# A change to a kernel

A Trainium2 kernel in raw Bass. Each change is traced through the code before it is run; then its result is given, and at the end why.

## The kernel

This version passes the check below.

~~~python
from contextlib import ExitStack
import concourse.bass as bass
from concourse import mybir
F32 = mybir.dt.float32
F32R = mybir.dt.float32r
I32 = mybir.dt.int32
ALU = mybir.AluOpType
ACTF = mybir.ActivationFunctionType
AX = mybir.AxisListType
def autoint(nc, X, table, WQ, WK, WV, WR, W1, b1, W2, b2, W3, b3, Wlin, out):
    BATCH, F = X.shape
    VOCAB = table.shape[0] // F
    D = table.shape[1]
    L = WQ.shape[0]
    H = 2
    DH = D // H
    N1, N2 = W1.shape[1], W2.shape[1]
    TB = 128
    TILES = BATCH // TB
    NP = TB // 2
    UP = 8
    C = UP * F
    UL = NP // UP
    NU = L * UL
    TOTAL = TILES * NU
    XC = NP * F
    FC = (F + 1) // 2
    LASTW = (F - 2 * (FC - 1)) * D
    BK = 4
    NB = FC // BK
    HF = H * F
    FOLDS = (F - 1).bit_length()
    KR = 64 + F
    W = 512
    KC = N1 // 128
    G = UP
    SR = 256
    YR = HF + D
    VS = 3
    PS = 2
    XS = 5
    EXP_AT, PV_AT, NEW_AT = 1, 2, 3
    LEAD = 2
    STEPS = TOTAL + NEW_AT + 1
    L1_AT = (NB + 1) // 2
    H1T_AT = NU - 3
    L1_STEPS = H1T_AT - L1_AT
    L1_TWICE = FC - L1_STEPS
    L2_AT = H1T_AT + 1
    ctx = ExitStack()
    with ctx:
        def sb(name, shape, dt=F32):
            return ctx.enter_context(nc.sbuf_tensor(name, shape, dt))
        def bank(name):
            return ctx.enter_context(nc.psum_tensor(name, [128, W], F32))
        def sem(name):
            return ctx.enter_context(nc.semaphore(name))
        ident = sb("ident", [128, 128])
        ones_c = sb("ones_c", [128, 1])
        w_hi = sb("w_hi", [128, L, 3 * 128], F32R)
        w_lo = sb("w_lo", [128, L, 3 * 128], F32R)
        w1 = sb("w1", [128, FC, N1])
        w2 = sb("w2", [128, KC, N2])
        b1_b = sb("b1_b", [128, N1])
        b2_b = sb("b2_b", [128, N2])
        w3_b = sb("w3_b", [128, N2])
        b3_b = sb("b3_b", [128, 1])
        wl_in = sb("wl_in", [F, 2, D])
        wl = sb("wl", [128, F])
        idx_in = sb("idx_in", [128, TILES, F], I32)
        f_off = sb("f_off", [128, F], I32)
        idx_t = sb("idx_t", [128, F], I32)
        emb = sb("emb", [128, F * D])
        embT = sb("embT", [128, 2, FC, TB])
        xs = sb("xs", [128, L + 1, XC])
        x_hi = sb("x_hi", [128, XS, C], F32R)
        x_lo = sb("x_lo", [128, XS, C], F32R)
        w_all = embT[:, 1].rearrange("q c b -> q (c b)")[:, 0:L * (3 * 128 + D)].rearrange("q (l c) -> q l c", l=L)
        yv = sb("yv", [128, L, UP, YR])
        v_sb = sb("v_sb", [KR, VS, H, G, DH])
        v_x = sb("v_x", [KR, VS, G, DH])
        mx = sb("mx", [KR, G, H])
        sd = sb("sd", [KR, G, H, F])
        pe_sb = sb("pe_sb", [KR, G, H, F])
        den = sb("den", [KR, G, H])
        rd = sb("rd", [KR, G, H])
        pn = sb("pn", [KR, PS, G, H, 64])
        pt = sb("pt", [KR, G, 2, F])
        red = sb("red", [128, TILES * NP])
        w_in = red[0:D, 0:2 * L * D].rearrange("q (k d) -> q k d", d=D)
        wT = red[0:D, 2 * L * D:4 * L * D].rearrange("q (k d) -> q k d", d=D)
        h1 = sb("h1", [128, N1])
        h1T = sb("h1T", [128, KC, 128])
        h2 = sb("h2", [128, N2])
        h2w = sb("h2w", [128, N2])
        dnn = sb("dnn", [128, TILES])
        att_o = sb("att_o", [128, TILES])
        dnn_o = sb("dnn_o", [128, TILES])
        tot = sb("tot", [128, TILES])
        y_out = sb("y_out", [TILES, 128])
        X0, X1, Ob, Mb = (bank(n) for n in ("X0", "X1", "Ob", "Mb"))
        XB = [X0, X1]
        SV = ctx.enter_context(nc.psum_tensor("SV", [128, 4 * W], F32))
        sv_regions = SV[0:KR, :].rearrange("q (g w) -> q g w", w=SR)
        sv_scores = sv_regions[:, :, 0:HF].rearrange("q g (h f) -> q g h f", f=F)
        sv_values = sv_regions[:, :, HF:HF + D].rearrange("q g (h c) -> q h g c", c=DH)
        ld_w = sem("ld_w")
        ld_i = sem("ld_i")
        ld_d = sem("ld_d")
        pre_pool = sem("pre_pool")
        pre_dve = sem("pre_dve")
        pre_pe = sem("pre_pe")
        weights_ready = sem("weights_ready")
        idx_ready = sem("idx_ready")
        idx_copied = sem("idx_copied")
        gathered = sem("gathered")
        first_gathered = [sem(f"first_gathered{k}") for k in range(NB)]
        tr_ps = sem("tr_ps")
        embT_ready = sem("embT_ready")
        shuffled = sem("shuffled")
        l1_ps = sem("l1_ps")
        h1_ready = sem("h1_ready")
        h1T_ps = sem("h1T_ps")
        h1T_ready = sem("h1T_ready")
        l2_ps = sem("l2_ps")
        h2_ready = sem("h2_ready")
        h2w_ready = sem("h2w_ready")
        lin_step = sem("lin_step")
        red_done = sem("red_done")
        red_last = sem("red_last")
        dchain = sem("dchain")
        xh_ready = sem("xh_ready")
        xl_ready = sem("xl_ready")
        y_ps = sem("y_ps")
        y_ready = sem("y_ready")
        sv_ps = sem("sv_ps")
        v_ready = sem("v_ready")
        v_moved = [sem(f"v_moved{k}") for k in range(VS)]
        mx_ready = sem("mx_ready")
        sd_ready = sem("sd_ready")
        e_ready = sem("e_ready")
        den_ready = sem("den_ready")
        rd_ready = sem("rd_ready")
        pn_ready = sem("pn_ready")
        t_ps = sem("t_ps")
        pt_ready = sem("pt_ready")
        o_ps = sem("o_ps")
        x_new = sem("x_new")
        fin_pe = sem("fin_pe")
        fin_dve = sem("fin_dve")
        fin_act = sem("fin_act")
        stored = sem("stored")
        LD_W = 16 * (2 + 2 * L + 2 * L + 2)
        LD_D = 16 * 7
        block = ctx.enter_context(nc.Block())
        def half(tile, j):
            return tile[:, j * (G // 2):(j + 1) * (G // 2)].rearrange("q g h f -> q (g h f)")
        def layer_of(u):
            return (u % NU) // UL
        def tile_step(s):
            return s // NU, s % NU
        def layer_cols(u):
            return slice((u % UL) * C, (u % UL + 1) * C)
        def x_pair(u, e, p):
            at = (u % UL) * C + p * F
            return xs[64 * e:64 * e + D, layer_of(u), at:at + F]
        def at_least(eng, semaphore, value):
            if value > 0:
                eng.wait_ge(semaphore, value)
        @block.sync
        def _(sp):
            sp.dma_start(idx_in[:], X.rearrange("(t p) f -> p t f", p=TB)).then_inc(ld_i, 16)
            sp.dma_start(w_in[:, 0:L, :], WQ.rearrange("l d c -> d l c")).then_inc(ld_w, 16)
            sp.dma_start(w_in[:, L:2 * L, :], WK.rearrange("l d c -> d l c")).then_inc(ld_w, 16)
            sp.wait_ge(pre_pool, 1)
            for l in range(L):
                for e in range(2):
                    lo = 64 * e
                    sp.dma_start(w_all[lo:lo + D, l, 256 + lo:256 + lo + D], WR[l]).then_inc(ld_w, 16)
                    sp.dma_start(w_all[lo:lo + D, l, 384:384 + D], WV[l]).then_inc(ld_w, 16)
            for e in range(2):
                sp.dma_start(wl_in[:, e, :], Wlin.rearrange("(f d) o -> f (d o)", f=F)).then_inc(ld_w, 16)
            sp.dma_start(w1[:, 0:FC - 1, :],
                         W1[0:(FC - 1) * 128, :].rearrange("(c p) n -> p c n", p=128)).then_inc(ld_d, 16)
            sp.dma_start(w1[0:LASTW, FC - 1, :], W1[(FC - 1) * 128:, :]).then_inc(ld_d, 16)
            sp.dma_start(w2[:], W2.rearrange("(c p) n -> p c n", p=128)).then_inc(ld_d, 16)
            sp.dma_start(b1_b[:], b1[None, :].to_broadcast([128, N1])).then_inc(ld_d, 16)
            sp.dma_start(b2_b[:], b2[None, :].to_broadcast([128, N2])).then_inc(ld_d, 16)
            sp.dma_start(w3_b[:], W3.rearrange("n o -> o n").to_broadcast([128, N2])).then_inc(ld_d, 16)
            sp.dma_start(b3_b[:], b3[None, :].to_broadcast([128, 1])).then_inc(ld_d, 16)
            for u in range(TOTAL):
                sp.wait_ge(v_ready, u + 1)
                for b in range(2):
                    lo, hi = 64 * b, 64 * (1 - b)
                    sp.dma_start(v_x[hi:hi + F, u % VS, :, :], v_sb[lo:lo + F, u % VS, 1 - b, :, :]).then_inc(v_moved[u % VS], 16)
            sp.wait_ge(fin_act, 1)
            sp.dma_start(out.rearrange("(t p) o -> t (p o)", p=128), y_out[:]).then_inc(stored, 16)
            sp.wait_ge(stored, 16)
        def shuffle(eng, t, k, e, odd):
            n = BK - 1 if odd and k == NB - 1 else BK
            src = embT[64 * odd:64 * odd + D, t % 2, k * BK:k * BK + n, NP * e:NP * (e + 1)]
            dst = xs[64 * e:64 * e + D, 0, :].rearrange("q (p f) -> q f p", f=F)
            f0 = 2 * BK * k + odd
            return eng.tensor_copy(dst[:, f0:f0 + 2 * (n - 1) + 1:2, :], src)
        @block.gpsimd
        def _(pool):
            nc.gpsimd.memset(w_all, 0.0).then_inc(pre_pool, 1)
            nc.gpsimd.iota(f_off[:], pattern=[[VOCAB, F]], base=0, channel_multiplier=0).then_inc(pre_pool, 1)
            nc.gpsimd.memset(ident[:], 0.0).then_inc(pre_pool, 1)
            pool.wait_ge(pre_pool, 3)
            nc.gpsimd.affine_select(out=ident[:], in_=ident[:], compare_op=ALU.not_equal, fill=1.0, base=0,
                                    pattern=[[-1, 128]], channel_multiplier=1).then_inc(pre_pool, 1)
            nc.gpsimd.memset(pn[:], 0.0).then_inc(pre_pool, 1)
            def gather(t):
                for f in range(F):
                    done = gathered if t else first_gathered[f // (2 * BK)]
                    nc.gpsimd.indirect_dma_start(
                        out=emb[:, f * D:(f + 1) * D], out_offset=None, in_=table,
                        in_offset=bass.IndirectOffsetOnAxis(ap=idx_t[:, f:f + 1], axis=0),
                    ).then_inc(done, 16)
            def gather_for(t):
                at_least(pool, tr_ps, t * NB)
                if t > 1:
                    pool.wait_ge(shuffled, t * NB * 4)
                nc.gpsimd.tensor_copy(idx_t[:], idx_in[:, t, :]).then_inc(idx_copied, 1)
                pool.wait_ge(idx_copied, t + 1)
                gather(t)
            def shuffle_for(t):
                for k in range(NB):
                    pool.wait_ge(embT_ready, t * NB + k + 1)
                    if k == 0:
                        at_least(pool, red_done, (t - 1) * UL)
                        pool.wait_ge(sv_ps, 2 * ((t - 1) * NU + UL))
                        pool.wait_ge(xl_ready, (t - 1) * NU + UL)
                    for e in range(2):
                        for odd in range(2):
                            at_least(pool, shuffled, t * NB * 4 + k * 4 + e * 2 + odd)
                            shuffle(nc.gpsimd, t, k, e, odd).then_inc(shuffled, 1)
            def lin(t, k):
                n_steps = (t * UL + k) * FOLDS
                pool.wait_ge(x_new, t * NU + (L - 1) * UL + k + 1)
                pool.wait_ge(shuffled, min(t + 2, TILES) * NB * 4)
                at_least(pool, red_done, t * UL + k)
                prod = xs[:, L, k * C:(k + 1) * C].rearrange("p (n f) -> p n f", f=F)
                nc.gpsimd.tensor_tensor(prod, prod, wl[:, None, :].to_broadcast([128, UP, F]),
                                        ALU.mult).then_inc(lin_step, 1)
                n, done = F, 1
                while n > 1:
                    half = (n + 1) // 2
                    pool.wait_ge(lin_step, n_steps + done)
                    at = t * NP + k * UP
                    dst = red[:, at:at + UP] if n == 2 else prod[:, :, 0:n - half]
                    a, b = prod[:, :, 0:n - half], prod[:, :, half:n]
                    if n == 2:
                        a, b = a.rearrange("p n o -> p (n o)"), b.rearrange("p n o -> p (n o)")
                    nc.gpsimd.tensor_tensor(dst, a, b, ALU.add).then_inc(red_done if n == 2 else lin_step, 1)
                    n, done = half, done + 1
            pool.wait_ge(idx_ready, 1)
            gather_for(0)
            gather_for(1)
            for t in range(TILES):
                if t + 1 < TILES:
                    shuffle_for(t + 1)
                if t + 2 < TILES:
                    gather_for(t + 2)
                for k in range(UL):
                    if t < TILES - 1 or k < UL - 1:
                        lin(t, k)
        @block.tensor
        def _(pe):
            pe.wait_ge(pre_pool, 5)
            pe.wait_ge(ld_w, LD_W)
            for k in range(2 * L):
                nc.tensor.transpose(X0[0:D, k * D:(k + 1) * D], w_in[:, k, :], ident[0:D, 0:D])
            nc.tensor.transpose(X1[0:128, 0:F], wl_in[:].rearrange("f e d -> f (e d)"),
                                ident[0:F, 0:F]).then_inc(pre_pe, 1)
            pe.wait_ge(pre_dve, 1)
            for l in range(L):
                for h in range(H):
                    for e in range(2):
                        last = nc.tensor.matmul([Ob, Mb][h][64 * e:64 * e + D, l * D:(l + 1) * D],
                                                wT[DH * h:DH * (h + 1), L + l, :],
                                                wT[DH * h:DH * (h + 1), l, :], start=True, stop=True)
            last.then_inc(pre_pe, 1)
            pe.wait_ge(weights_ready, 1)
            pe.wait_ge(ld_d, LD_D)
            def embedding(t, k):
                for c in range(BK):
                    n = k * BK + c
                    w = LASTW if n == FC - 1 else 128
                    last = nc.tensor.transpose(Mb[0:w, c * 128:(c + 1) * 128], emb[:, n * 128:n * 128 + w], ident[:])
                last.then_inc(tr_ps, 1)
            def next_embedding(t, k):
                if k == 0:
                    pe.wait_ge(gathered, (t + 1) * 16 * F)
                    at_least(pe, h2_ready, t)
                pe.wait_ge(embT_ready, (t + 1) * NB + k)
                embedding(t + 1, k)
            def dense(t, s):
                if s < L1_AT:
                    k = min(2 * s + 1, NB - 1)
                    if t + 1 < TILES:
                        next_embedding(t, k)
                elif s < H1T_AT:
                    i = s - L1_AT
                    if i == 0:
                        if t + 1 < TILES:
                            pe.wait_ge(embT_ready, (t + 2) * NB)
                        at_least(pe, h2_ready, t)
                    for n in ([2 * i, 2 * i + 1] if i < L1_TWICE else [i + L1_TWICE]):
                        w = LASTW if n == FC - 1 else 128
                        last = nc.tensor.matmul(Mb[:], embT[0:w, t % 2, n, :], w1[0:w, n, :],
                                                start=(n == 0), stop=(n == FC - 1))
                    if s == H1T_AT - 1:
                        last.then_inc(l1_ps, 1)
                elif s == H1T_AT:
                    pe.wait_ge(h1_ready, t + 1)
                    for c in range(KC):
                        last = nc.tensor.transpose(Mb[:, c * 128:(c + 1) * 128], h1[:, c * 128:(c + 1) * 128], ident[:])
                    last.then_inc(h1T_ps, 1)
                else:
                    pe.wait_ge(h1T_ready, t + 1)
                    for c in range((s - L2_AT) * (KC // 2), (s - L2_AT + 1) * (KC // 2)):
                        last = nc.tensor.matmul(Mb[:, 0:N2], h1T[:, c, :], w2[:, c, :], start=(c == 0), stop=(c == KC - 1))
                    if s == L2_AT + 1:
                        last.then_inc(l2_ps, 1)
            def product(out_ps, l, at, slot):
                nc.tensor.matmul(out_ps, w_hi[:, l, at:at + 128], x_lo[:, slot, :], start=True, stop=False)
                nc.tensor.matmul(out_ps, w_lo[:, l, at:at + 128], x_hi[:, slot, :], start=False, stop=False)
                return nc.tensor.matmul(out_ps, w_hi[:, l, at:at + 128], x_hi[:, slot, :], start=False, stop=True)
            def transposes(u, j):
                for g in range(G // 2):
                    last = nc.tensor.transpose(XB[j][0:KR, g * 128:g * 128 + KR],
                                               pn[:, u % PS, j * (G // 2) + g, :, :].rearrange("q h f -> q (h f)")[:, 0:KR],
                                               ident[0:KR, 0:KR])
                last.then_inc(t_ps, 1)
            def scores(u):
                l = layer_of(u)
                for j in range(2):
                    at_least(pe, sd_ready, 2 * (u - 1) + j + 1)
                    for pp in range(2):
                        for e, b in ((0, 0), (1, 1), (0, 1), (1, 0)):
                            p = 4 * j + 2 * pp + b
                            at = ((2 * j + e) * 2 + pp) * SR
                            last = nc.tensor.matmul(SV[64 * b:64 * b + F, at:at + YR], x_pair(u, e, p),
                                                    yv[64 * e:64 * e + D, l, p, :],
                                                    start=True, stop=True, skip_group_check=True)
                    last.then_inc(sv_ps, 1)
            def attended(u):
                pe.wait_ge(v_moved[u % VS], 32 * (u // VS + 1))
                for p in range(UP):
                    j, pp, b = p // 4, p % 4 // 2, p % 2
                    if p % 4 == 0:
                        pe.wait_ge(pt_ready, 2 * u + j + 1)
                    for e in range(2):
                        g = (2 * j + e) * 2 + pp
                        for h in range(H):
                            lo, po = 64 * h, 64 * e + DH * h
                            v = v_sb[lo:lo + F, u % VS, h, g, :] if b == h else v_x[lo:lo + F, u % VS, g, :]
                            last = nc.tensor.matmul(Ob[po:po + DH, p * F:(p + 1) * F], v, pt[lo:lo + F, g, b, :],
                                                    start=False, stop=True, skip_group_check=True)
                last.then_inc(o_ps, 1)
            for k in range(NB):
                pe.wait_ge(first_gathered[k], 16 * min(2 * BK, F - 2 * BK * k))
                at_least(pe, embT_ready, k)
                embedding(0, k)
            for s in range(STEPS):
                t, ts = tile_step(s)
                u = s - PV_AT
                if s < TOTAL:
                    if ts < NB // 2 and t + 1 < TILES:
                        next_embedding(t, 2 * ts)
                    pe.wait_ge(xl_ready, s + 1)
                    for h in range(H):
                        at_least(pe, pt_ready, 2 * (u - 1) + h + 1)
                        product(XB[h][:, 0:C], layer_of(s), h * 128, s % XS).then_inc(y_ps, 1)
                    dense(t, ts)
                if 0 <= u < TOTAL:
                    at_least(pe, x_new, u)
                    product(Ob[:, 0:C], layer_of(u), 256, u % XS)
                    pe.wait_ge(pn_ready, u + 1)
                    for j in range(2):
                        pe.wait_ge(y_ready, min(2 * s + j + 1, 2 * TOTAL))
                        transposes(u, j)
                if s < TOTAL:
                    pe.wait_ge(y_ready, 2 * s + 2)
                    scores(s)
                if 0 <= u < TOTAL:
                    attended(u)
            pe.wait_ge(red_done, TILES * UL - 1)
            pe.wait_ge(red_last, 1)
            for t in range(TILES):
                for e in range(2):
                    lo = 64 * e
                    last = nc.tensor.matmul(X0[lo:lo + NP, t:t + 1], red[lo:lo + D, t * NP:(t + 1) * NP],
                                            ones_c[lo:lo + D, :], start=True, stop=True)
            last.then_inc(fin_pe, 1)
            pe.wait_ge(fin_dve, 2)
            nc.tensor.transpose(X1[0:TILES, 0:128], tot[:], ident[:]).then_inc(fin_pe, 1)
        @block.scalar
        def _(act):
            def evacuate_embedding(t, k):
                act.wait_ge(tr_ps, t * NB + k + 1)
                n = BK - 1 if k == NB - 1 else BK
                last = nc.scalar.copy(embT[:, t % 2, k * BK:k * BK + n, :].rearrange("q c b -> q (c b)"), Mb[:, 0:n * 128])
                if n < BK:
                    last = nc.scalar.copy(embT[0:LASTW, t % 2, k * BK + n, :], Mb[0:LASTW, n * 128:])
                last.then_inc(embT_ready, 1)
            def split_high(u):
                if u % NU < UL:
                    act.wait_ge(shuffled, (u // NU + 1) * NB * 4)
                else:
                    act.wait_ge(x_new, u - UL + 1)
                at_least(act, o_ps, u - XS + 1)
                nc.scalar.copy(x_hi[:, u % XS, :], xs[:, layer_of(u), layer_cols(u)]).then_inc(xh_ready, 1)
            act.wait_ge(weights_ready, 1)
            for k in range(NB):
                evacuate_embedding(0, k)
            for u in range(LEAD):
                split_high(u)
            for s in range(STEPS):
                t, ts = tile_step(s)
                more = s < TOTAL and t + 1 < TILES
                u = s - NEW_AT
                if 0 <= u < TOTAL:
                    act.wait_ge(o_ps, u + 1)
                    if layer_of(u) == L - 1:
                        at_least(act, red_done, (u // NU - 1) * UL + u % UL + 1)
                    nc.scalar.activation(xs[:, layer_of(u) + 1, layer_cols(u)], Ob[:, 0:C], ACTF.Relu).then_inc(x_new, 1)
                if more and ts < NB // 2:
                    evacuate_embedding(t + 1, 2 * ts)
                if s < TOTAL:
                    at_least(act, sv_ps, 2 * s)
                    for h in range(H):
                        act.wait_ge(y_ps, 2 * s + h + 1)
                        nc.scalar.copy(yv[:, layer_of(s), :, h * F:(h + 1) * F],
                                       XB[h][:, 0:C].rearrange("q (p f) -> q p f", f=F)).then_inc(y_ready, 1)
                if more and ts < L1_AT:
                    evacuate_embedding(t + 1, min(2 * ts + 1, NB - 1))
                u = s - EXP_AT
                if 0 <= u < TOTAL:
                    at_least(act, pn_ready, u)
                    for j in range(2):
                        act.wait_ge(sd_ready, 2 * u + j + 1)
                        nc.scalar.activation(half(pe_sb, j), half(sd, j), ACTF.Exp).then_inc(e_ready, 1)
                if s + LEAD < TOTAL:
                    split_high(s + LEAD)
                if s < TOTAL and ts == H1T_AT:
                    act.wait_ge(h1T_ps, t + 1)
                    nc.scalar.activation(h1T[:].rearrange("q k b -> q (k b)"), Mb[:], ACTF.Relu).then_inc(h1T_ready, 1)
                u = s - PV_AT
                if 0 <= u < TOTAL:
                    at_least(act, o_ps, u)
                    for j in range(2):
                        act.wait_ge(t_ps, 2 * u + j + 1)
                        nc.scalar.copy(pt[:, j * (G // 2):(j + 1) * (G // 2), :, :].rearrange("q g b f -> q (g b) f"),
                                       XB[j][0:KR, :].rearrange("q (n f) -> q n f", f=64)[:, :, 0:F]).then_inc(pt_ready, 1)
            act.wait_ge(fin_pe, 2)
            nc.scalar.activation(y_out[:], X1[0:TILES, 0:128], ACTF.Sigmoid).then_inc(fin_act, 1)
        @block.vector
        def _(dve):
            nc.vector.memset(SV[:], 0.0)
            nc.vector.memset(ones_c[:], 1.0)
            dve.wait_ge(ld_i, 16)
            dve.wait_ge(pre_pool, 2)
            nc.vector.tensor_tensor(idx_in[:], idx_in[:],
                                    f_off[:, None, :].to_broadcast([128, TILES, F]), ALU.add).then_inc(idx_ready, 1)
            dve.wait_ge(pre_pe, 1)
            nc.vector.tensor_copy(wl[:], X1[:, 0:F])
            nc.vector.tensor_copy(red[0:D, 2 * L * D:4 * L * D], X0[0:D, 0:2 * L * D]).then_inc(pre_dve, 1)
            for l in range(L):
                nc.vector.tensor_copy(yv[:, l, :, HF:YR], w_all[:, l:l + 1, 384:384 + D].to_broadcast([128, UP, D]))
            dve.wait_ge(pre_pe, 2)
            for e in range(2):
                lo = 64 * e
                for h in range(H):
                    last = nc.vector.tensor_copy(
                        w_all[lo:lo + D, :, h * 128 + lo:h * 128 + lo + D],
                        [Ob, Mb][h][lo:lo + D, 0:L * D].rearrange("q (l d) -> q l d", l=L))
            last.then_inc(dchain, 1)
            dve.wait_ge(dchain, 1)
            nc.vector.tensor_copy(w_hi[:], w_all[:, :, 0:384]).then_inc(dchain, 1)
            dve.wait_ge(dchain, 2)
            nc.vector.tensor_tensor(w_lo[:], w_all[:, :, 0:384], w_hi[:], ALU.subtract).then_inc(weights_ready, 1)
            dve.wait_ge(ld_d, LD_D)
            def split_low(u):
                dve.wait_ge(xh_ready, u + 1)
                nc.vector.tensor_tensor(x_lo[:, u % XS, :], xs[:, layer_of(u), layer_cols(u)], x_hi[:, u % XS, :],
                                        ALU.subtract).then_inc(xl_ready, 1)
            for k in range(NB):
                dve.wait_ge(embT_ready, k + 1)
                for e in range(2):
                    for odd in range(2):
                        shuffle(nc.vector, 0, k, e, odd).then_inc(shuffled, 1)
            for u in range(LEAD):
                split_low(u)
            for s in range(TOTAL):
                t, ts = tile_step(s)
                at_least(dve, o_ps, s - VS + 1)
                for j in range(2):
                    gs = slice(j * (G // 2), (j + 1) * (G // 2))
                    dve.wait_ge(sv_ps, 2 * s + j + 1)
                    nc.vector.tensor_reduce(mx[:, gs, :], sv_scores[:, gs], AX.X, ALU.max).then_inc(mx_ready, 1)
                    copied = nc.vector.tensor_copy(v_sb[:, s % VS, :, gs, :], sv_values[:, :, gs])
                    if j == 1:
                        copied.then_inc(v_ready, 1)
                    dve.wait_ge(mx_ready, 2 * s + j + 1)
                    at_least(dve, e_ready, 2 * (s - 1) + j + 1)
                    nc.vector.tensor_tensor(sd[:, gs], sv_scores[:, gs],
                                            mx[:, gs, :, None].to_broadcast([KR, G // 2, H, F]),
                                            ALU.subtract).then_inc(sd_ready, 1)
                if s + LEAD < TOTAL:
                    split_low(s + LEAD)
                dve.wait_ge(e_ready, 2 * s + 2)
                nc.vector.tensor_reduce(den[:], pe_sb[:], AX.X, ALU.add).then_inc(den_ready, 1)
                dve.wait_ge(den_ready, s + 1)
                nc.vector.reciprocal(rd[:], den[:]).then_inc(rd_ready, 1)
                dve.wait_ge(rd_ready, s + 1)
                at_least(dve, t_ps, 2 * (s - PS + 1))
                nc.vector.tensor_tensor(pn[:, s % PS, :, :, 0:F], pe_sb[:], rd[:, :, :, None].to_broadcast([KR, G, H, F]),
                                        ALU.mult).then_inc(pn_ready, 1)
                if ts == H1T_AT - 2:
                    dve.wait_ge(l1_ps, t + 1)
                    nc.vector.tensor_tensor(h1[:], Mb[:], b1_b[:], ALU.add).then_inc(h1_ready, 1)
                if ts == L2_AT:
                    dve.wait_ge(l2_ps, t + 1)
                    nc.vector.tensor_tensor(h2[:], Mb[:, 0:N2], b2_b[:], ALU.add).then_inc(h2_ready, 1)
                if ts == L2_AT + 1:
                    dve.wait_ge(h2_ready, t + 1)
                    nc.vector.scalar_tensor_tensor(out=h2w[:], in0=h2[:], scalar=0.0, in1=w3_b[:],
                                                   op0=ALU.max, op1=ALU.mult).then_inc(h2w_ready, 1)
                    dve.wait_ge(h2w_ready, t + 1)
                    nc.vector.tensor_reduce(dnn[:, t:t + 1], h2w[:], AX.X, ALU.add)
            dve.wait_ge(x_new, TOTAL)
            prod = xs[:, L, XC - C:].rearrange("p (n f) -> p n f", f=F)
            nc.vector.tensor_tensor(prod, prod, wl[:, None, :].to_broadcast([128, UP, F]), ALU.mult).then_inc(dchain, 1)
            dve.wait_ge(dchain, 3)
            nc.vector.tensor_reduce(red[:, TILES * NP - UP:], prod, AX.X, ALU.add).then_inc(red_last, 1)
            dve.wait_ge(fin_pe, 1)
            nc.vector.tensor_scalar(att_o[:], X0[:, 0:TILES], 0.0, None, ALU.max)
            nc.vector.tensor_scalar(dnn_o[:], dnn[:], b3_b[:, 0:1], 0.0, ALU.add, ALU.max).then_inc(fin_dve, 1)
            dve.wait_ge(fin_dve, 1)
            nc.vector.tensor_tensor(tot[:], att_o[:], dnn_o[:], ALU.add).then_inc(fin_dve, 1)
_INS = ["r_X", "L0_rec_emb_table", "L0_rec_WQ", "L0_rec_WK", "L0_rec_WV", "L0_rec_WR", "L0_rec_W1", "L0_rec_b1",
        "L0_rec_W2", "L0_rec_b2", "L0_rec_W3", "L0_rec_b3", "L0_rec_Wlin"]
def kernel(**inputs):
    import numpy as np
    import concourse.bacc as bacc
    from concourse.bass_utils import run_bass_kernel_spmd
    nc = bacc.Bacc("TRN2", target_bir_lowering=False, num_devices=1)
    arrays, args = {}, []
    for name in _INS:
        a = np.ascontiguousarray(inputs[name])
        arrays[name] = a
        args.append(nc.dram_tensor(name, a.shape, mybir.dt.from_np(a.dtype), kind="ExternalInput").ap())
    out = nc.dram_tensor("y", (inputs["r_X"].shape[0], 1), F32, kind="ExternalOutput").ap()
    autoint(nc, *args, out)
    r = run_bass_kernel_spmd(nc, [arrays], core_ids=[0])
    return r.results[0]["y"]
~~~

## The check

Each version is built for the chip and then run in the instruction-level simulator with its race detector on. The run must end, and the outputs must be finite and agree with the reference within bounds. A version can fail by a data race, a semaphore race, a deadlock, NaN or inf, wrong values, a read of memory that it has not written, or a refusal by the build. The simulator fills memory that was never written with NaN and refuses most reads of bytes that still belong to an earlier tile.

## Change 1, to the kernel above

~~~diff
--- before.py
+++ after.py
@@ -28,11 +28,13 @@
     LASTW = (F - 2 * (FC - 1)) * D
     BK = 4
     NB = FC // BK
+    ER = 10
     HF = H * F
     FOLDS = (F - 1).bit_length()
     KR = 64 + F
     W = 512
     KC = N1 // 128
+    EAT = W - TB
     G = UP
     SR = 256
     YR = HF + D
@@ -42,11 +44,17 @@
     EXP_AT, PV_AT, NEW_AT = 1, 2, 3
     LEAD = 2
     STEPS = TOTAL + NEW_AT + 1
-    L1_AT = (NB + 1) // 2
-    H1T_AT = NU - 3
-    L1_STEPS = H1T_AT - L1_AT
-    L1_TWICE = FC - L1_STEPS
+    L1_STEPS = FC - 1
+    H1T_AT = L1_STEPS
     L2_AT = H1T_AT + 1
+    GAP = 2
+    def chunk_step(t, n):
+        return (t - 1) * NU + n - 3 if t > 1 else n + 1
+    def chunk_at(s):
+        t, n = ((s + 3) // NU + 1, (s + 3) % NU) if s > FC else (1, s - 1)
+        return (t, n) if 0 < t < TILES and 0 <= n < FC else None
+    def shuffle_step(t, k):
+        return max(chunk_step(t, BK * k + BK - 1) + 1, (t - 1) * NU + UL + 1 + k)
     ctx = ExitStack()
     with ctx:
         def sb(name, shape, dt=F32):
@@ -69,8 +77,8 @@
         wl = sb("wl", [128, F])
         idx_in = sb("idx_in", [128, TILES, F], I32)
         f_off = sb("f_off", [128, F], I32)
-        idx_t = sb("idx_t", [128, F], I32)
-        emb = sb("emb", [128, F * D])
+        idx_t = sb("idx_t", [128, 2, F], I32)
+        emb = sb("emb", [128, ER, 2 * D])
         embT = sb("embT", [128, 2, FC, TB])
         xs = sb("xs", [128, L + 1, XC])
         x_hi = sb("x_hi", [128, XS, C], F32R)
@@ -113,8 +121,9 @@
         weights_ready = sem("weights_ready")
         idx_ready = sem("idx_ready")
         idx_copied = sem("idx_copied")
-        gathered = sem("gathered")
-        first_gathered = [sem(f"first_gathered{k}") for k in range(NB)]
+        gathered = [sem(f"gathered{k}") for k in range(ER)]
+        first_tr_ps = sem("first_tr_ps")
+        first_embT = sem("first_embT")
         tr_ps = sem("tr_ps")
         embT_ready = sem("embT_ready")
         shuffled = sem("shuffled")
@@ -155,6 +164,11 @@
         block = ctx.enter_context(nc.Block())
         def half(tile, j):
             return tile[:, j * (G // 2):(j + 1) * (G // 2)].rearrange("q g h f -> q (g h f)")
+        def landed(t, n):
+            done = sum(16 * min(2, F - 2 * m) for m in range(n % ER, n + 1, ER))
+            return t * sum(16 * min(2, F - 2 * m) for m in range(n % ER, FC, ER)) + done
+        def chunk_count(t, n):
+            return (t - 1) * FC + n + 1
         def layer_of(u):
             return (u % NU) // UL
         def tile_step(s):
@@ -211,35 +225,31 @@
             nc.gpsimd.affine_select(out=ident[:], in_=ident[:], compare_op=ALU.not_equal, fill=1.0, base=0,
                                     pattern=[[-1, 128]], channel_multiplier=1).then_inc(pre_pool, 1)
             nc.gpsimd.memset(pn[:], 0.0).then_inc(pre_pool, 1)
-            def gather(t):
-                for f in range(F):
-                    done = gathered if t else first_gathered[f // (2 * BK)]
+            def gather(t, n):
+                if n == 0:
+                    nc.gpsimd.tensor_copy(idx_t[:, t % 2, :], idx_in[:, t, :]).then_inc(idx_copied, 1)
+                    pool.wait_ge(idx_copied, t + 1)
+                before = t * FC + n - ER
+                if 0 <= before < FC:
+                    pool.wait_ge(first_tr_ps, before // BK + 1)
+                elif before >= FC:
+                    pool.wait_ge(tr_ps, before - FC + 1)
+                for f in range(2 * n, min(2 * n + 2, F)):
                     nc.gpsimd.indirect_dma_start(
-                        out=emb[:, f * D:(f + 1) * D], out_offset=None, in_=table,
-                        in_offset=bass.IndirectOffsetOnAxis(ap=idx_t[:, f:f + 1], axis=0),
-                    ).then_inc(done, 16)
-            def gather_for(t):
-                at_least(pool, tr_ps, t * NB)
-                if t > 1:
-                    pool.wait_ge(shuffled, t * NB * 4)
-                nc.gpsimd.tensor_copy(idx_t[:], idx_in[:, t, :]).then_inc(idx_copied, 1)
-                pool.wait_ge(idx_copied, t + 1)
-                gather(t)
-            def shuffle_for(t):
-                for k in range(NB):
-                    pool.wait_ge(embT_ready, t * NB + k + 1)
-                    if k == 0:
-                        at_least(pool, red_done, (t - 1) * UL)
-                        pool.wait_ge(sv_ps, 2 * ((t - 1) * NU + UL))
-                        pool.wait_ge(xl_ready, (t - 1) * NU + UL)
-                    for e in range(2):
-                        for odd in range(2):
-                            at_least(pool, shuffled, t * NB * 4 + k * 4 + e * 2 + odd)
-                            shuffle(nc.gpsimd, t, k, e, odd).then_inc(shuffled, 1)
+                        out=emb[:, n % ER, f % 2 * D:(f % 2 + 1) * D], out_offset=None, in_=table,
+                        in_offset=bass.IndirectOffsetOnAxis(ap=idx_t[:, t % 2, f:f + 1], axis=0),
+                    ).then_inc(gathered[n % ER], 16)
+            def shuffle_for(t, k):
+                pool.wait_ge(embT_ready, (t - 1) * FC + BK * (k + 1))
+                pool.wait_ge(sv_ps, 2 * ((t - 1) * NU + UL))
+                pool.wait_ge(xl_ready, (t - 1) * NU + UL)
+                for e in range(2):
+                    for odd in range(2):
+                        pool.wait_ge(shuffled, t * NB * 4 + k * 4 + e * 2 + odd)
+                        shuffle(nc.gpsimd, t, k, e, odd).then_inc(shuffled, 1)
             def lin(t, k):
                 n_steps = (t * UL + k) * FOLDS
                 pool.wait_ge(x_new, t * NU + (L - 1) * UL + k + 1)
-                pool.wait_ge(shuffled, min(t + 2, TILES) * NB * 4)
                 at_least(pool, red_done, t * UL + k)
                 prod = xs[:, L, k * C:(k + 1) * C].rearrange("p (n f) -> p n f", f=F)
                 nc.gpsimd.tensor_tensor(prod, prod, wl[:, None, :].to_broadcast([128, UP, F]),
@@ -256,16 +266,22 @@
                     nc.gpsimd.tensor_tensor(dst, a, b, ALU.add).then_inc(red_done if n == 2 else lin_step, 1)
                     n, done = half, done + 1
             pool.wait_ge(idx_ready, 1)
-            gather_for(0)
-            gather_for(1)
-            for t in range(TILES):
-                if t + 1 < TILES:
-                    shuffle_for(t + 1)
-                if t + 2 < TILES:
-                    gather_for(t + 2)
-                for k in range(UL):
-                    if t < TILES - 1 or k < UL - 1:
-                        lin(t, k)
+            for n in range(FC):
+                gather(0, n)
+            for s in range(TOTAL):
+                t, ts = tile_step(s)
+                at_least(pool, sv_ps, 2 * s)
+                for ahead in range(s + GAP if s else 0, s + GAP + 1):
+                    if chunk_at(ahead):
+                        gather(*chunk_at(ahead))
+                for k in range(NB):
+                    if t + 1 < TILES and s == shuffle_step(t + 1, k):
+                        shuffle_for(t + 1, k)
+                unit = s - NEW_AT - 1
+                if unit >= 0 and layer_of(unit) == L - 1:
+                    lin(unit // NU, unit % UL)
+            for unit in range(TOTAL - NEW_AT - 1, TOTAL - 1):
+                lin(unit // NU, unit % UL)
         @block.tensor
         def _(pe):
             pe.wait_ge(pre_pool, 5)
@@ -284,41 +300,35 @@
             last.then_inc(pre_pe, 1)
             pe.wait_ge(weights_ready, 1)
             pe.wait_ge(ld_d, LD_D)
-            def embedding(t, k):
+            def first_embedding(k):
+                at_least(pe, first_embT, k)
                 for c in range(BK):
                     n = k * BK + c
                     w = LASTW if n == FC - 1 else 128
-                    last = nc.tensor.transpose(Mb[0:w, c * 128:(c + 1) * 128], emb[:, n * 128:n * 128 + w], ident[:])
-                last.then_inc(tr_ps, 1)
-            def next_embedding(t, k):
-                if k == 0:
-                    pe.wait_ge(gathered, (t + 1) * 16 * F)
-                    at_least(pe, h2_ready, t)
-                pe.wait_ge(embT_ready, (t + 1) * NB + k)
-                embedding(t + 1, k)
+                    pe.wait_ge(gathered[n % ER], landed(0, n))
+                    last = nc.tensor.transpose(Mb[0:w, c * 128:(c + 1) * 128], emb[:, n % ER, 0:w], ident[:])
+                last.then_inc(first_tr_ps, 1)
+            def embedding(t, n):
+                w = LASTW if n == FC - 1 else 128
+                pe.wait_ge(gathered[n % ER], landed(t, n))
+                at_least(pe, embT_ready, chunk_count(t, n) - 1)
+                nc.tensor.transpose(Ob[0:w, EAT:EAT + TB], emb[:, n % ER, 0:w], ident[:]).then_inc(tr_ps, 1)
             def dense(t, s):
-                if s < L1_AT:
-                    k = min(2 * s + 1, NB - 1)
-                    if t + 1 < TILES:
-                        next_embedding(t, k)
-                elif s < H1T_AT:
-                    i = s - L1_AT
-                    if i == 0:
-                        if t + 1 < TILES:
-                            pe.wait_ge(embT_ready, (t + 2) * NB)
+                if s < L1_STEPS:
+                    if s == 0:
                         at_least(pe, h2_ready, t)
-                    for n in ([2 * i, 2 * i + 1] if i < L1_TWICE else [i + L1_TWICE]):
+                    for n in ([0, 1] if s == 0 else [s + 1]):
                         w = LASTW if n == FC - 1 else 128
                         last = nc.tensor.matmul(Mb[:], embT[0:w, t % 2, n, :], w1[0:w, n, :],
                                                 start=(n == 0), stop=(n == FC - 1))
-                    if s == H1T_AT - 1:
+                    if s == L1_STEPS - 1:
                         last.then_inc(l1_ps, 1)
                 elif s == H1T_AT:
                     pe.wait_ge(h1_ready, t + 1)
                     for c in range(KC):
                         last = nc.tensor.transpose(Mb[:, c * 128:(c + 1) * 128], h1[:, c * 128:(c + 1) * 128], ident[:])
                     last.then_inc(h1T_ps, 1)
-                else:
+                elif s < L2_AT + 2:
                     pe.wait_ge(h1T_ready, t + 1)
                     for c in range((s - L2_AT) * (KC // 2), (s - L2_AT + 1) * (KC // 2)):
                         last = nc.tensor.matmul(Mb[:, 0:N2], h1T[:, c, :], w2[:, c, :], start=(c == 0), stop=(c == KC - 1))
@@ -361,15 +371,12 @@
                                                     start=False, stop=True, skip_group_check=True)
                 last.then_inc(o_ps, 1)
             for k in range(NB):
-                pe.wait_ge(first_gathered[k], 16 * min(2 * BK, F - 2 * BK * k))
-                at_least(pe, embT_ready, k)
-                embedding(0, k)
+                first_embedding(k)
+            pe.wait_ge(first_embT, NB)
             for s in range(STEPS):
                 t, ts = tile_step(s)
                 u = s - PV_AT
                 if s < TOTAL:
-                    if ts < NB // 2 and t + 1 < TILES:
-                        next_embedding(t, 2 * ts)
                     pe.wait_ge(xl_ready, s + 1)
                     for h in range(H):
                         at_least(pe, pt_ready, 2 * (u - 1) + h + 1)
@@ -377,7 +384,12 @@
                     dense(t, ts)
                 if 0 <= u < TOTAL:
                     at_least(pe, x_new, u)
+                    if chunk_at(s - 1):
+                        pe.wait_ge(embT_ready, chunk_count(*chunk_at(s - 1)))
                     product(Ob[:, 0:C], layer_of(u), 256, u % XS)
+                if chunk_at(s):
+                    embedding(*chunk_at(s))
+                if 0 <= u < TOTAL:
                     pe.wait_ge(pn_ready, u + 1)
                     for j in range(2):
                         pe.wait_ge(y_ready, min(2 * s + j + 1, 2 * TOTAL))
@@ -399,13 +411,17 @@
             nc.tensor.transpose(X1[0:TILES, 0:128], tot[:], ident[:]).then_inc(fin_pe, 1)
         @block.scalar
         def _(act):
-            def evacuate_embedding(t, k):
-                act.wait_ge(tr_ps, t * NB + k + 1)
+            def first_embedding(k):
+                act.wait_ge(first_tr_ps, k + 1)
                 n = BK - 1 if k == NB - 1 else BK
-                last = nc.scalar.copy(embT[:, t % 2, k * BK:k * BK + n, :].rearrange("q c b -> q (c b)"), Mb[:, 0:n * 128])
+                last = nc.scalar.copy(embT[:, 0, k * BK:k * BK + n, :].rearrange("q c b -> q (c b)"), Mb[:, 0:n * 128])
                 if n < BK:
-                    last = nc.scalar.copy(embT[0:LASTW, t % 2, k * BK + n, :], Mb[0:LASTW, n * 128:])
-                last.then_inc(embT_ready, 1)
+                    last = nc.scalar.copy(embT[0:LASTW, 0, k * BK + n, :], Mb[0:LASTW, n * 128:])
+                last.then_inc(first_embT, 1)
+            def evacuate_embedding(t, n):
+                w = LASTW if n == FC - 1 else 128
+                act.wait_ge(tr_ps, chunk_count(t, n))
+                nc.scalar.copy(embT[0:w, t % 2, n, :], Ob[0:w, EAT:EAT + TB]).then_inc(embT_ready, 1)
             def split_high(u):
                 if u % NU < UL:
                     act.wait_ge(shuffled, (u // NU + 1) * NB * 4)
@@ -415,28 +431,25 @@
                 nc.scalar.copy(x_hi[:, u % XS, :], xs[:, layer_of(u), layer_cols(u)]).then_inc(xh_ready, 1)
             act.wait_ge(weights_ready, 1)
             for k in range(NB):
-                evacuate_embedding(0, k)
+                first_embedding(k)
             for u in range(LEAD):
                 split_high(u)
             for s in range(STEPS):
                 t, ts = tile_step(s)
-                more = s < TOTAL and t + 1 < TILES
                 u = s - NEW_AT
                 if 0 <= u < TOTAL:
                     act.wait_ge(o_ps, u + 1)
                     if layer_of(u) == L - 1:
                         at_least(act, red_done, (u // NU - 1) * UL + u % UL + 1)
                     nc.scalar.activation(xs[:, layer_of(u) + 1, layer_cols(u)], Ob[:, 0:C], ACTF.Relu).then_inc(x_new, 1)
-                if more and ts < NB // 2:
-                    evacuate_embedding(t + 1, 2 * ts)
+                if chunk_at(s - 1):
+                    evacuate_embedding(*chunk_at(s - 1))
                 if s < TOTAL:
                     at_least(act, sv_ps, 2 * s)
                     for h in range(H):
                         act.wait_ge(y_ps, 2 * s + h + 1)
                         nc.scalar.copy(yv[:, layer_of(s), :, h * F:(h + 1) * F],
                                        XB[h][:, 0:C].rearrange("q (p f) -> q p f", f=F)).then_inc(y_ready, 1)
-                if more and ts < L1_AT:
-                    evacuate_embedding(t + 1, min(2 * ts + 1, NB - 1))
                 u = s - EXP_AT
                 if 0 <= u < TOTAL:
                     at_least(act, pn_ready, u)
@@ -488,7 +501,7 @@
                 nc.vector.tensor_tensor(x_lo[:, u % XS, :], xs[:, layer_of(u), layer_cols(u)], x_hi[:, u % XS, :],
                                         ALU.subtract).then_inc(xl_ready, 1)
             for k in range(NB):
-                dve.wait_ge(embT_ready, k + 1)
+                dve.wait_ge(first_embT, k + 1)
                 for e in range(2):
                     for odd in range(2):
                         shuffle(nc.vector, 0, k, e, odd).then_inc(shuffled, 1)
~~~

### Trace

**Step 1. Hunks in order.**
- Constants: `ER = 10`, `EAT = W - TB`, a new `L1_STEPS`/`H1T_AT`, `GAP`, `chunk_step`, `chunk_at`, `shuffle_step`.
- Buffers: `idx_t` gets two slots and `emb` becomes a ring of ten chunks.
- Semaphores: `gathered` becomes a list; `first_tr_ps` and `first_embT` are added; `first_gathered` goes.
- Helpers: `landed`, `chunk_count`.
- Pool: gather per chunk, shuffle per k, `lin` without its shuffled wait, one loop over s.
- PE: first tile through `Mb`, later chunks through `Ob[0:w, EAT:EAT + TB]`; layer 1 is spread over 19 steps.
- Act: one chunk evacuated per step from `Ob`.
- DVE: first shuffle waits on `first_embT`.

**Step 2. Sizes.** The inputs are not printed. Chunks of 128 with two features give D=64, and `[F, 2, D]` with odd handling of the last chunk needs F odd. F=39 fits: FC=20, NB=5, C=312. L=3 fits the old `L1_TWICE`: NU=24, UL=8. The numbers below use these. Then EAT=384, and columns 384..511 are disjoint from `Ob[:, 0:312]`.

**Step 3. Chunk schedule.** s=0 gives n=-1, so None; s=1 gives (1,0); s=20 gives (1,19); s=21 gives 24//24+1=2, n=0, which matches `chunk_step(2,0)=21`. Remainders 20..23 give None. Near the end t reaches TILES and is refused. Each chunk is visited once, in order, so `chunk_count` agrees with the `tr_ps` increments.

**Step 4. Gather ring.** Can a slot be overwritten early? For tile 0, n=10..19 waits `first_tr_ps` 1,1,1,1,2,2,2,2,3,3. First embedding k=2 needs chunks 10 and 11, which need only count 1; k=4 needs count 3. No cycle. Chunk (1,10): before=20, waits `tr_ps` 1, the chunk of PE step 1; the pool is at s=9. Chunk (2,0): before=30, waits `tr_ps` 11. A slot's next DMAs follow PE's full wait on the previous use, so `gathered[n % ER]` mixes no two uses; two DMAs share a count, but PE waits for their full sum.

**Step 5. `idx_t`.** Tile 2 rewrites slot 0 at pool s=19, after `sv_ps` 38; PE had already waited for every tile 0 gather. Tile 3 rewrites slot 1 at s=43, long after chunk (1,19) at step 20. Closed by `at_least(pool, sv_ps, 2 * s)`.

**Step 6. Pool progress.** PE step s needs the gather of pool step s-2, which needs `sv_ps` 2(s-2). `lin` at pool step s handles unit s-4, whose `x_new` comes at act step s-1. Shuffle (1,4) runs at step 21, waits `embT_ready` 20 from act step 21, and act step 22 waits `shuffled` 40 for `split_high(24)`. Each dependence points backward. The tail range TOTAL-4..TOTAL-2 supplies the remaining `lin` units; the last belongs to DVE.

**Step 7. Shuffle and its dropped wait.** It writes `xs[:, 0]`; readers are scores (`sv_ps`) and both splits (`xl_ready`), and both waits remain. `lin` works on `xs[:, L]`, so losing its shuffled wait exposes nothing. The first pool shuffle waits `shuffled` 20, DVE's total, so the two increment sources are ordered.

**Step 8. `embT` and the dense part.** Chunk (2,0) overwrites slot 0 after step 21; layer 1 of tile 0 ended at ts=18. Slot 1 held `w_all`; act waited `weights_ready`. Dense of tile 1 starts at step 24, and PE waited `embT_ready` 20 at step 21. DVE waits `l1_ps` at ts=17 and PE gives it at 18, needing `xl_ready` 19, which DVE made at s=16. Layer 2 runs at 20 and 21, and `elif s < L2_AT + 2` stops there. `Mb` reuse closes on `h2_ready`.

**Step 9. Bank collisions on `Ob`.** Act reads chunk s-1 at act step s, after `o_ps` s-2, which is attended of PE step s-1. PE does not touch `Ob` again before `pe.wait_ge(embT_ready, chunk_count(*chunk_at(s - 1)))`, and it waits `x_new` for the Relu read. Step 1 has no other `Ob` user. No collision.

**Step 10. Written-bits of `Ob`.** PE order in step 3, u=1: `product(Ob[:, 0:C], ...)` opens with `start=True` and leaves the residual with bits set; then `embedding(1,2)` transposes into `Ob[0:128, 384:512]`; then `transposes`, `scores`, and `attended(1)`, whose matmuls have `start=False` onto columns 0..311.

What does the transpose do to those bits? The Trainium skill's PSUM page says a `first_mm` matmul clears the bits of the whole 2 KiB bank on every quadrant it writes, data untouched, and that a later matmul without it overwrites where the bit is clear.

Does an fp32 transpose carry `first_mm`? The call shows no flag. In the kernel, `h1` transposes go into `Mb` straight after layer 1's matmuls set its bits, and `pn` transposes go into `XB[j]` straight after the y products set theirs. Nothing clears between, and the passing results need the old values replaced. That fits a flag that starts a group. The other possibility, a transpose that overwrites without touching bits, is not ruled out by the printed lines.

With the flag, w=128 clears all four quadrants. Then `attended` writes its P·V over the residual of each 32-partition, 39-column piece instead of adding to it. Relu receives attention without X·WR. For n=19, w=64 clears only quadrants 0 and 1, so half the partitions lose it.

**Step 11. Extent.** Chunk steps 2..20 and later ones with u ≥ 0 hit most units of all layers, for every tile but those near the end. Everything stays finite and no semaphore is involved.

**Step 12. Weighing.** Queues, rings, `embT` and bank timing close. The one fault is the transpose between `product` and `attended` in bank `Ob`, present on every schedule since PE order fixes it. The residual term would be lost and the output would be finite and wrong. The remaining doubt is whether the transpose call really clears the bank's bits.

Verdict before the run: it gives wrong values (chance of passing: 29 in 100).

### Result

The version failed with a data race.

~~~text
RaceCondition: Serialization hazard (Pool instruction with Q7 core 4 reading SBUF partitions 64-79 then Pool instruction with Q7 core 0 reading SBUF partitions 64-79): the earlier instruction completes at semaphore $117 >= 96 and engine Pool has only waited for $117 >= 64 when the current instruction issues; two Q7 cores both reading, or both writing, the same 16 SBUF partitions at the same time can corrupt data and hang the Pool engine (seen on trn2 hardware). Make the Pool engine wait for the earlier instruction's completion before it issues the current one.
Earlier instruction:
I-1443 :  PL DMACopy out=[dt.float32@emb_set+1088:[[1280, 128], [1, 64]]] in=[dt.float32@L0_rec_emb_table_set:[[64, 39000], [1, 64]], dt.int32@idx_t_set+56:[[78, 128], [1, 1]], R[Pool_last_index_1441]] queue=qPoolDynamic mode=Copy oob_is_err=True cce_op=AluOpType.bypass single_packet=False ant_dge_precooked=False  update:S[gathered8]+=16
Current instruction:
I-1466 :  PL TensorCopy wait:S[shuffled]>=21 out=[dt.float32@xs_set+1:[[9984, 64], [2, 4], [39, 64]]] in=[dt.float32@embT_set+330240:[[5120, 64], [128, 4], [1, 64]]]  update:S[shuffled]++1
~~~

## Trying a fix

The message pairs I-1443, the gather of chunk (1,8), f=17, with I-1466, the shuffle k=0, e=0, odd=1 at pool step 9. I-1443 lets core 4 read `idx_t` on 64-79 and completes at `gathered8` 96; I-1466 reads `embT` from partition 64 with core 0. Waiting `sv_ps` 18 proves chunks only through (1,7), so (1,8), (1,9) and (1,10) can be open. The per-step gathers set this off. The repair needs their full counts before a shuffle. The same slip stands twice more: the dropped `red_done` wait leaves `lin` of unit 16 open before the shuffle at step 21, and the last shuffle is open when later gathers and `lin` issue, since the `shuffled` waits of `gather_for` and `lin` are gone. Waits inside `shuffle_for` cover every side.

~~~diff
--- before.py
+++ after.py
@@ -241,4 +241,11 @@
                     ).then_inc(gathered[n % ER], 16)
             def shuffle_for(t, k):
+                s = shuffle_step(t, k)
+                for ahead in range(s, s + GAP + 1):
+                    if chunk_at(ahead):
+                        nt, n = chunk_at(ahead)
+                        pool.wait_ge(gathered[n % ER], landed(nt, n))
+                units = s - NEW_AT - 1
+                at_least(pool, red_done, units // NU * UL + max(0, units % NU - (L - 1) * UL))
                 pool.wait_ge(embT_ready, (t - 1) * FC + BK * (k + 1))
                 pool.wait_ge(sv_ps, 2 * ((t - 1) * NU + UL))
@@ -248,4 +255,5 @@
                         pool.wait_ge(shuffled, t * NB * 4 + k * 4 + e * 2 + odd)
                         shuffle(nc.gpsimd, t, k, e, odd).then_inc(shuffled, 1)
+                pool.wait_ge(shuffled, t * NB * 4 + (k + 1) * 4)
             def lin(t, k):
                 n_steps = (t * UL + k) * FOLDS
~~~

Every awaited gather, `lin` and shuffle is already issued by Pool, so the waits close the core hazard on both sides without a cycle. The counts come from `landed`; `red_done` needs 1 at step 21 and 8 per finished tile later. The main risk is the doubt of step 10: the transpose into `Ob` between `product` and `attended` may clear written-bits and lose the residual, a fault the race would have hidden. Chance of passing: 40 in 100.

The patched version gave wrong values.

~~~text
output 0 (2048, 1): relative error 2.165e-01 (under 2e-2 is asked for); farthest at (2, 0): 1.0 for 0.5
~~~

### A second try, on top of the first

The first try's fault is gone: no core hazard is reported, and the wrong values that it hid now show, relative error 2.165e-01. Step 10 of the trace foresaw them. At PE step s, `product` leaves the residual in `Ob` with its bits set. Then `embedding` transposes into columns 384 to 511 of that bank, and the bits of the written quadrants are likely cleared there, the residual's columns 0 to 311 included. The `start=False` matmuls of `attended` then overwrite X·WR instead of adding to it. The change set this off by placing `embedding` between the two. The repair must keep every bank-clearing write out of that interval: `embedding` goes before `product`, after the `x_new` and `embT_ready` waits, so that `start=True` comes last. Chunk data stays, because only bits are cleared.

~~~diff
--- before.py
+++ after.py
@@ -395,8 +395,8 @@
                     if chunk_at(s - 1):
                         pe.wait_ge(embT_ready, chunk_count(*chunk_at(s - 1)))
-                    product(Ob[:, 0:C], layer_of(u), 256, u % XS)
                 if chunk_at(s):
                     embedding(*chunk_at(s))
                 if 0 <= u < TOTAL:
+                    product(Ob[:, 0:C], layer_of(u), 256, u % XS)
                     pe.wait_ge(pn_ready, u + 1)
                     for j in range(2):
~~~

`product` now opens its group after the transpose, so `attended` finds the bits set over all of columns 0 to 311. Both waits still precede the first write into `Ob`, and Act reads the new chunk after `o_ps` of the same PE step, or, at step 2, before `product` through `embT_ready`. The gather of chunk s comes from Pool step s-2, so no cycle arises. What remains is the chance of a second source of wrong values. Chance of passing: 88 in 100.

The patched version passed the check.

The patched version passes the check and was not run on a chip. The first run shows that the added waits end the reported core hazard. The second shows that moving `embedding` before `product` restores the values; the written-bits were not read directly. One reason in the first try was wrong: the dropped `red_done` wait asked for `(t - 1) * UL`, which is 0 for tile 1, so it would not have covered unit 16. That `lin` stood open at step 21 because the new loop issues it before the shuffle. The patches cure both faults. They give up gathers in flight during a shuffle, and `product` now waits for its step's chunk. Running shuffles before that step's gathers would leave the newest chunk out of the waits.

## Why change 1 failed

The core rule comes from the message, and the Trainium skill's GPSIMD page agrees that consecutive Pool instructions are no barrier between cores. A chip is exposed too, since the message cites trn2 hardware. Before the change, a shuffle's `embT_ready` wait followed PE's wait for the whole tile's gathers; `shuffled` and `red_done` waits kept later gathers and `lin` apart from the shuffles.

The second rule is the PSUM page's: a write that opens a group clears the bits of its whole bank in the quadrants it writes. Such a write may not stand between a partial sum in one of those quadrants and the `start=False` matmuls that add to it, even at disjoint columns. Before the change the later transposes used `Mb`, outside that interval.

The trace in hindsight. No step compared start partitions of neighbouring Pool instructions. Step 7 came nearest and closed on xs readers: "losing its shuffled wait exposes nothing". That was false: shuffle (1,4) runs at s=21, and `lin` follows on the same queue. Only memory overlap was checked, never which core serves partition 64. `embT[64 * odd:64 * odd + D` beside a gather over all 128 partitions showed it. Steps 4 and 6 tested slot reuse and deadlock, which is a different question.

Step 10 found the second fault: with the race gone the output was finite and wrong, and the patched version, with the transpose before `product`, passes. That fits its reading of an unprinted flag. Step 12 carried this on rightly but was false in saying that "Queues, rings, `embT` and bank timing close" and that the transpose was the one fault.

To carry over. When Pool instructions whose operands start at different partitions follow one another, as gathers over all partitions and shuffles from partition 64 do here, check that each earlier Pool instruction, gathers in flight included, is waited for by completion before a different Q7 core reads the same 16 partitions that it reads, or writes the same 16 partitions that it writes. When a wait between Pool instructions is removed, test it for this as well as for data overlap. When a transpose moves into a bank that is also used for a sum, and writes a quadrant of that sum, keep it out of the span from the matmul that starts the sum to the last one that adds to it, even if the columns are disjoint.
